# A change to a kernel

A Trainium2 kernel in raw Bass. Each change is traced through the code before it is run; then its result is given, and at the end why.

## The inputs

From the reference program:

~~~python
kernel_name = 'mk_conv_attn_hybrid_d2_conv_nhwc768_r4_b21587'
~~~

The reference program's inputs, by name, type and shape:

~~~text
x: float32 [16, 16, 16, 192]
L0_conv_W1: float32 [48, 192]
L0_conv_b1: float32 [48]
L0_conv_W2: float32 [192, 48]
L0_conv_b2: float32 [192]
L1_attn_Wq: float32 [192, 192]
L1_attn_bq: float32 [192]
L1_attn_Wk: float32 [192, 16]
L1_attn_bk: float32 [16]
L1_attn_Wv: float32 [192, 16]
L1_attn_bv: float32 [16]
L1_ffn_gate_w: float32 [8, 192]
L1_ffn_gate_bank: float32 [8, 192, 384]
L1_ffn_up_bank: float32 [8, 192, 384]
L1_ffn_down_bank: float32 [8, 384, 192]
~~~

## The kernel

This version passes the check below. Parts that the changes do not touch are left out, as marked.

~~~python
from contextlib import ExitStack
import concourse.bass as bass
from concourse import mybir
F32 = mybir.dt.float32
F32R = mybir.dt.float32r
I32 = mybir.dt.int32
ALU = mybir.AluOpType
ACT = mybir.ActivationFunctionType
AX = mybir.AxisListType
P = 128
IMAGES, SIDE, C = 16, 16, 192
SEQ = SIDE * SIDE
TOKENS = IMAGES * SEQ
DH = 48
DP = 64
# ... lines 16 to 22 stand in the diff
QUADS = TILES // QT
HT, HR = 2, 4
LAG = 3
LAG_OUT = LAG + 1
RING = 2
XR = 12
AHEAD = 7
AT_ONCE = 3
YR = XR
SR = PADS = 4
TILES_USED = 2 * TOKENS // P + EXPERTS - 1
TILES_MAX = -(-TILES_USED // XR) * XR
GC = C + CB
ROW = GC + 8
EARLY = (QUADS - 2) * QT
EPS = 1e-5
SCALE = HD ** -0.5
def quad(i, s):
    return RING * i + s
def turned(i, r):
    return i + r // RING, r % RING
def made(n):
    return n + 1 + RING
def freed(n):
    return n + 1
def bcast(ap, axis, n):
    v = ap.unsqueeze(axis)
    shape = list(v.shape)
    shape[axis] = n
    return v.broadcast_to(shape)
def program(nc, x, xT, w1, w2, lowpass, wqkv, cos, sin, gate, wgu, down, tri, ident, iotas, ytab, out):
# ... lines 54 to 56 left out
    with ExitStack() as whole:
        def keep(name, shape, dt=F32):
            return whole.enter_context(nc.sbuf_tensor(name, shape, dt))
        wa_hi = keep("wa_hi", [P, EXPERTS, 2 * HID], F32R)
        wa_lo = keep("wa_lo", [P, EXPERTS, 2 * HID], F32R)
        wb_hi = keep("wb_hi", [P, EXPERTS, 2 * HID], F32R)
        wb_lo = keep("wb_lo", [P, EXPERTS, 2 * HID], F32R)
        wd = keep("wd", [P, EXPERTS, 3, 2, C], F32R)
# ... lines 65 to 68 left out
        xs = keep("xs", [P, TILES, C])
        shift, rstd = keep("shift", [P, TILES]), keep("rstd", [P, TILES])
        lg = keep("lg", [P, TILES, EXPERTS])
        wqa, wqb = keep("wqa", [P, QW]), keep("wqb", [CB + 1, QW])
        gate_w = keep("gate_w", [P, 6 * EXPERTS])
        cos_t, sin_t = keep("cos_t", [P, QT, 24]), keep("sin_t", [P, QT, 24])
        tables = [(dst[:, 2 * h:2 * h + 2, :], src.rearrange("(h p) d -> p h d", p=P))
                  for dst, src in ((cos_t, cos), (sin_t, sin)) for h in range(2)]
        later = [(wqa[:], wqkv[0:P, :]), (wqb[:], wqkv[P:C + 1, :]), (gate_w[:], gate)] + tables
        down_in = whole.enter_context(nc.semaphore("down_in"))
        conv_phase(nc, xs, shift, rstd, x_tiles, xT, w1, w2, lowpass, wgu, wa_hi, wa_lo, wb_hi, wb_lo, ytab, eye, ident,
                   later, down, wd, down_in)
        scattered = [whole.enter_context(nc.semaphore(f"scattered{s}")) for s in range(SR)]
        with ExitStack() as middle:
            choice = [middle.enter_context(nc.sbuf_tensor(n, [P, TILES, EXPERTS], F32)) for n in ("pr", "m1", "m2", "both", "gates", "desc")]
            attention_phase(nc, xs, shift, rstd, eye, wqa, wqb, cos_t, sin_t, gate_w, rows, row_tiles, wd, down_in, lg, choice, iotas[1], out, wa_hi)
            routing_phase(nc, lg, choice, tri, iotas, row_tiles, idx_map, tile_exp, switch, out, scattered)
        expert_phase(nc, eye, rows, out, wa_hi, wa_lo, wb_hi, wb_lo, wd, idx_map, tile_exp, switch, scattered)
class Scope:
    def __init__(self, nc, stack, phase):
        self.nc, self.stack, self.phase = nc, stack, phase
    def sb(self, name, shape, dt=F32):
        return self.stack.enter_context(self.nc.sbuf_tensor(f"{self.phase}_{name}", shape, dt))
    def ps(self, name, shape):
        return self.stack.enter_context(self.nc.psum_tensor(f"{self.phase}_{name}", shape, F32))
    def sem(self, name):
        return self.stack.enter_context(self.nc.semaphore(f"{self.phase}_{name}"))
def conv_phase(nc, xs, shift, rstd, x_tiles, xT, w1, w2, lowpass, wgu, wa_hi, wa_lo, wb_hi, wb_lo, ytab, eye, ident,
               later, down, wd, down_in):
    with ExitStack() as stack:
        a = Scope(nc, stack, "conv")
        w1a, w1b = a.sb("w1a", [P, P]), a.sb("w1b", [CB + 1, P])
        w2s = a.sb("w2s", [P, C])
# ... lines 102 to 109 left out
        w2_hi, w2_lo = a.sb("w2_hi", [P, C], F32R), a.sb("w2_lo", [P, C], F32R)
# ... lines 111 to 132 left out
        with nc.Block() as block:
            @block.sync
            def _(sp):
                sp.wait_ge(wide, 2)
                sp.dma_start(w1a[:, 0:DH], w1[0:P, :]).then_inc(w1_in, 16)
                sp.dma_start(w1b[:, 0:DH], w1[P:C + 1, :]).then_inc(w1_in, 16)
                def load(i, s):
                    q = quad(i, s)
                    sp.wait_ge(w1_done, freed(q))
                    sp.dma_start(xta[:, s, :], xT[0:P, bass.ts(q, QT * P)]).then_inc(xt_in[s], 16)
                    sp.dma_start(xtb[0:CB, s, :], xT[P:C, bass.ts(q, QT * P)]).then_inc(xt_in[s], 16)
                def load_rows(i, s):
                    at = bass.ts(quad(i, s), QT)
                    sp.dma_start(xs[:, at, :], x_tiles[:, at, :]).then_inc(x_in[s], 16)
                def load_weights(i, s):
                    q = quad(i, s)
                    sp.wait_ge(lo_done, freed(q))
                    sp.wait_ge(lob_done, freed(q))
                    sp.dma_start(stage[:, s, 0], wgu[0:P, q, :]).then_inc(stage_in[s], 16)
                    for k in range(2):
                        sp.dma_start(stage[k * CB:(k + 1) * CB, s, 1], wgu[P:C, q, :]).then_inc(stage_in[s], 16)
# ... lines 154 to 164 left out
                with sp.Fori(1, QUADS // RING) as i:
                    for s in range(RING):
                        load(i, s)
                        load_rows(i, s)
                        load_weights(*turned(i, s - 1))
                load_weights(QUADS // RING - 1, 1)
                for dst, src in later:
                    sp.dma_start(dst, src).then_inc(later_in, 16)
                for e in range(EXPERTS):
                    sp.dma_start(wd[:, e, :, 1, :].bitcast(F32),
                                 down[e].rearrange("(k p) c -> p k c", p=P)).then_inc(down_in, 16)
                sp.wait_ge(later_in, 16 * len(later))
            @block.tensor
            def _(pe):
# ... lines 179 to 183 left out
                def in_product(i, s):
                    q = quad(i, s)
                    pe.wait_ge(xt_in[s], 32 * i + 32)
                    pe.wait_ge(gelu_done, freed(q))
                    for t in range(QT):
                        at = ps_w1[:, s, t * P:(t + 1) * P]
                        nc.tensor.matmul(at, xta[:, s, bass.ts(t, P)], w1a[:], start=True, stop=False)
                        last = nc.tensor.matmul(at, xtb[:, s, bass.ts(t, P)], w1b[:], start=False, stop=True)
                    last.then_inc(w1_done, 1)
                def lowpass_product(i, s):
                    q = quad(i, s)
                    pe.wait_ge(g_lo_done, made(q))
                    pe.wait_ge(abs_done, freed(q))
# ... lines 197 to 202 left out
                def out_product(i, s):
                    q = quad(i, s)
                    pe.wait_ge(yt_lo_done, made(q))
                    pe.wait_ge(added, freed(q))
                    for m in range(2):
                        for h in range(2):
                            at = ps_c[:, s, m, h * C:(h + 1) * C]
                            both = yt_hl[:, s, m, bass.ts(h, P)]
# ... lines 211 to 217 left out
                with pe.Fori(1, QUADS // RING) as i:
# ... lines 219 to 224 left out
                last = QUADS // RING - 1
# ... lines 226 to 229 left out
            def _(act):
# ... lines 231 to 235 left out
                nc.scalar.activation(lp_hi[:], lp[:], ACT.Copy)
                nc.scalar.activation(w2_hi[:], w2s[:], ACT.Copy).then_inc(const_hi_done, 1)
                def gelu(i, s):
                    q = quad(i, s)
                    act.wait_ge(w1_done, made(q))
                    act.wait_ge(fft_done, freed(q))
                    act.wait_ge(g_lo_done, freed(q))
# ... lines 243 to 246 left out
                    nc.scalar.activation(g_hi[:, s], g[:, s], ACT.Copy).then_inc(gelu_done, 1)
                def magnitude(i, s):
                    q = quad(i, s)
                    act.wait_ge(fft_done, made(q))
                    act.wait_ge(w2_done, freed(q))
                    act.wait_ge(yt_lo_done, freed(q))
                    nc.scalar.activation(yt[:, s, :], ps_f[:, s, 0:SEQ], ACT.Abs, bias=y_bias[:, 0:1])
                    for m in range(2):
                        b = slice(DP * m, DP * (m + 1))
                        ins = nc.scalar.activation(yt_hl[b, s, m, :], ps_f[b, s, 0:SEQ], ACT.Abs, bias=y_bias[b, 0:1])
                    ins.then_inc(abs_done, 1)
                def split(i, s):
                    act.wait_ge(stage_in[s], 48 * i + 48)
                    nc.scalar.activation(wa_hi[:, quad(i, s), :], stage[:, s, 0], ACT.Copy)
                    nc.scalar.activation(wb_hi[:, quad(i, s), :], stage[:, s, 1], ACT.Copy).then_inc(hi_done, 1)
# ... lines 262 to 264 left out
                split(0, 0)
                with act.Fori(1, QUADS // RING) as i:
                    gelu(i, 0)
                    magnitude(i - 1, 1)
                    split(i - 1, 1)
                    gelu(i, 1)
                    magnitude(i, 0)
                    split(i, 0)
                last = QUADS // RING - 1
                magnitude(last, 1)
                split(last, 1)
            @block.gpsimd
            def _(pool):
# ... lines 278 to 285 left out
                def split(i, s):
                    q = quad(i, s)
                    pool.wait_ge(hi_done, made(q))
                    pool.sem_inc(pool_turn, 1)
                    nc.gpsimd.tensor_tensor(wa_lo[:, q, :], stage[:, s, 0], wa_hi[:, q, :].bitcast(F32),
                                            ALU.subtract).then_inc(lo_done, 1)
                def deviation(i, s):
                    row_deviation(nc, pool, quad(i, s), s, mv, vtmp, minus, half, shift, rstd, mv_done, eps_done,
                                  pow_done, mean_done, dev_done, pool_turn)
                split(0, 0)
                with pool.Fori(1, QUADS // RING) as i:
                    split(i - 1, 1)
                    deviation(i - 1, 0)
                    split(i, 0)
                    deviation(i - 1, 1)
                last = QUADS // RING - 1
                split(last, 1)
# ... lines 303 to 305 left out
            def _(dve):
# ... lines 307 to 316 left out
                def finish(i, s):
                    q = quad(i, s)
                    dve.wait_ge(x_in[s], 16 * i + 16)
                    dve.wait_ge(w2_done, made(q))
                    for m in range(2):
                        at = xs[:, bass.ts(2 * q + m, 2), :]
                        ins = nc.vector.tensor_tensor(
                            at, ps_c[:, s, m, 0:2 * C].rearrange("p (h c) -> p h c", h=2), at, ALU.add)
                    ins.then_inc(added, 1)
                    row_statistics(nc, dve, q, s, xs, stats, mv, added, stats_done, mv_done, pow_done, mean_done, dve_turn)
# ... lines 327 to 330 left out
                def g_low(i, s):
                    q = quad(i, s)
                    dve.wait_ge(gelu_done, made(q))
                    dve.wait_ge(fft_done, freed(q))
                    nc.vector.tensor_tensor(g_lo[:, s], g[:, s], g_hi[:, s].bitcast(F32),
                                            ALU.subtract).then_inc(g_lo_done, 1)
                def yt_low(i, s):
                    q = quad(i, s)
                    dve.wait_ge(abs_done, made(q))
                    dve.wait_ge(w2_done, freed(q))
                    for m in range(2):
                        b, o = slice(DP * m, DP * (m + 1)), slice(DP * (1 - m), DP * (2 - m))
                        ins = nc.vector.tensor_tensor(yt_hl[o, s, m, :], yt[b, s], yt_hl[b, s, m, :].bitcast(F32),
                                                      ALU.subtract)
                    ins.then_inc(yt_lo_done, 1)
                def split(i, s):
                    q = quad(i, s)
                    dve.wait_ge(hi_done, made(q))
                    nc.vector.tensor_tensor(wb_lo[:, q, :], stage[:, s, 1], wb_hi[:, q, :].bitcast(F32),
                                            ALU.subtract).then_inc(lob_done, 1)
# ... lines 351 to 353 left out
                split(0, 0)
                with dve.Fori(1, QUADS // RING) as i:
# ... lines 356 to 358 left out
                    split(i - 1, 1)
# ... lines 360 to 362 left out
                    split(i, 0)
                last = QUADS // RING - 1
# ... lines 365 to 367 left out
                split(last, 1)
def row_statistics(nc, dve, q, s, xs, stats, mv, written, stats_done, mv_done, pow_done, mean_done, dve_turn):
    dve.wait_ge(written, made(q))
    dve.sem_inc(dve_turn, 1)
    for t in range(QT):
        ins = nc.vector.bn_stats(stats[:, s, t, :], xs[:, QT * q + t, :])
    ins.then_inc(stats_done, 1)
    dve.wait_ge(stats_done, made(q))
    dve.wait_ge(pow_done, freed(q))
    dve.wait_ge(mean_done, freed(q))
    dve.sem_inc(dve_turn, 1)
    for t in range(QT):
        ins = nc.vector.bn_aggr(mv[:, s, t, :], stats[:, s, t, :])
    ins.then_inc(mv_done, 1)
def row_deviation(nc, pool, q, s, mv, vtmp, minus, half, shift, rstd, mv_done, eps_done, pow_done, mean_done,
                  dev_done, pool_turn):
    pool.wait_ge(mv_done, made(q))
    pool.sem_inc(pool_turn, 1)
    nc.gpsimd.tensor_scalar(vtmp[:, s, :], mv[:, s, :, 1], EPS, None, ALU.add).then_inc(eps_done, 1)
    nc.gpsimd.tensor_scalar(minus[:, s, :], mv[:, s, :, 0], -1.0, None, ALU.mult).then_inc(mean_done, 1)
    pool.wait_ge(eps_done, made(q))
    pool.sem_inc(pool_turn, 1)
    nc.gpsimd.tensor_tensor(rstd[:, bass.ts(q, QT)], vtmp[:, s, :], half[:, 0:1].broadcast_to([P, QT]),
                            ALU.pow).then_inc(pow_done, 1)
    pool.wait_ge(pow_done, made(q))
    pool.wait_ge(mean_done, made(q))
# ... lines 394 to 405 stand in the diff
        ins = nc.scalar.activation(dst[:, t, :], xs[:, at, :], ACT.Identity, bias=shift[:, bass.ds(at, 1)],
                                   scale=rstd[:, bass.ds(at, 1)])
    return ins
def transposes(nc, src, eye, bank_a, bank_b):
    for t in range(QT):
        nc.tensor.transpose(bank_a[:, bass.ts(t, P)], src[:, t, 0:P], eye[:])
        ins = nc.tensor.transpose(bank_b[0:CB, bass.ts(t, P)], src[:, t, P:C], eye[:])
    return ins
def attention_phase(nc, xs, shift, rstd, eye, wqa, wqb, cos_t, sin_t, gate_w, rows, row_tiles, wd, down_in, lg, choice, desc_table, out, wa_hi):
    pr, desc = choice[0], choice[5]
    with ExitStack() as stack:
        a = Scope(nc, stack, "attn")
# ... lines 418 to 424 stand in the diff
        score, diff = a.sb("score", [P, RING, QT * HEADS]), a.sb("diff", [P, RING, QT * HEADS])
        ex, den = a.sb("ex", [P, RING, QT * HEADS]), a.sb("den", [P, RING, QT * HEADS])
        rec, wt = a.sb("rec", [P, RING, QT * HEADS]), a.sb("wt", [P, RING, QT * HEADS])
        stats, mv = a.sb("stats", [P, RING, QT, 6]), a.sb("mv", [P, RING, QT, 2])
        vtmp, half = a.sb("vtmp", [P, RING, QT]), a.sb("half", [P, 1])
        minus = a.sb("minus", [P, RING, QT])
        zero = a.sb("zero", [P, ROW])
# ... lines 432 to 441 stand in the diff
        pv_done, res_done = a.sem("pv_done"), a.sem("res_done")
        stats_done, mv_done = a.sem("stats_done"), a.sem("mv_done")
        eps_done, pow_done, mean_done = (a.sem(n) for n in ("eps_done", "pow_done", "mean_done"))
        dev_done = a.sem("dev_done")
        hi_done, pool_turn, dve_turn = a.sem("hi_done"), a.sem("pool_turn"), a.sem("dve_turn")
        desc_in, early_chain = a.sem("desc_in"), a.sem("early_chain")
        early_less, early_ex, early_chosen, early_gates = (a.sem(n) for n in ("early_less", "early_ex", "early_chosen", "early_gates"))
        xr_done, rtr_done, rev_done = a.sem("xr_done"), a.sem("rtr_done"), a.sem("rev_done")
        rows_out = [a.sem(f"rows_out{s}") for s in range(RING)]
        base_out = [a.sem(f"base_out{s}") for s in range(RING)]
        out_tiles = out[0:TOKENS, :].rearrange("(t p) c -> p t c", p=P)
        last = QUADS // RING - 1
        with nc.Block() as block:
            @block.sync
            def _(sp):
# ... lines 457 to 459 left out
                sp.wait_ge(filled, 2)
                sp.dma_start(rows[TOKENS:TOKENS + P, :], zero[:]).then_inc(stored, 16)
                def store(i, s):
                    q = quad(i, s)
                    sp.wait_ge(xr_done, made(q))
                    sp.dma_start(row_tiles[:, bass.ts(q, QT), 0:C], xr[:, s]).then_inc(rows_out[s], 16)
                    sp.dma_start(row_tiles[:, bass.ts(q, QT), C:GC], xr[:, s, :, P:C]).then_inc(rows_out[s], 16)
                    sp.wait_ge(res_done, made(q))
                    sp.dma_start(out_tiles[:, bass.ts(q, QT), :], xs[:, bass.ts(q, QT), :]).then_inc(base_out[s], 16)
                with sp.Fori(0, QUADS // RING) as i:
                    for s in range(RING):
                        store(i, s)
                sp.wait_ge(stored, 16)
                for s in range(RING):
                    sp.wait_ge(rows_out[s], 32 * (QUADS // RING + 1))
# ... lines 475 to 483 stand in the diff
                def turn(i, s):
                    q = quad(i, s)
# ... lines 486 to 539 stand in the diff
                    q = quad(i, s)
# ... lines 541 to 559 stand in the diff
                    nc.scalar.activation(ex[:, s], diff[:, s], ACT.Exp, scale=SCALE).then_inc(ex_done, 1)
                def split(e):
                    nc.scalar.activation(wd[:, e, :, 0, :], wd[:, e, :, 1, :].bitcast(F32), ACT.Copy).then_inc(hi_done, 1)
                def norm_route(i, s):
                    q = quad(i, s)
                    act.wait_ge(rows_out[s], 32 * i + 32)
# ... lines 566 to 587 stand in the diff
            @block.gpsimd
            def _(pool):
                for c in (pow_done, eps_done, mean_done, dev_done, kk_done, pv_done):
                    pool.sem_inc(c, RING)
                nc.gpsimd.memset(zero[:], 0.0).then_inc(filled, 1)
                nc.gpsimd.memset(half[:], -0.5).then_inc(filled, 1)
                pool.wait_ge(filled, 2)
                nc.gpsimd.memset(xb[CB:CB + 1, :, :], 1.0).then_inc(bias_row, 1)
# ... lines 596 to 606 stand in the diff
                    nc.gpsimd.tensor_tensor(kc[:], kr[:, :, 0:HD], cos_t[:, :, 0:HD], ALU.mult)
                    nc.gpsimd.tensor_tensor(kd[:], kr[:, :, 8:8 + HD], sin_t[:, :, 0:HD], ALU.mult).then_inc(rope_step, 1)
                    pool.wait_ge(rope_step, 3 * q + 3)
                    nc.gpsimd.tensor_tensor(kk[:, s], kc[:], kd[:], ALU.subtract).then_inc(kk_done, 1)
                def split(e):
                    pool.wait_ge(hi_done, e + 1)
                    pool.sem_inc(pool_turn, 1)
                    low = wd[:, e, :, 1, :]
                    nc.gpsimd.tensor_tensor(low, low.bitcast(F32), wd[:, e, :, 0, :].bitcast(F32), ALU.subtract)
# ... lines 616 to 633 stand in the diff
                    if n + 1 < QUADS:
                        rotate_key(*turned(0, n + 1))
# ... lines 636 to 660 stand in the diff
                    nc.vector.tensor_reduce(score[:, s], prod[:].rearrange("p t h d -> p (t h) d"), AX.X,
                                            ALU.add).then_inc(score_done, 1)
                    dve.wait_ge(score_done, made(q))
                    nc.vector.tensor_tensor(diff[:, s], score[:, s], score[:, s], ALU.subtract).then_inc(diff_done, 1)
                def weights(i, s):
                    q = quad(i, s)
                    dve.wait_ge(ex_done, made(q))
                    nc.vector.tensor_scalar(den[:, s], ex[:, s], float(HEADS), None, ALU.mult).then_inc(den_done, 1)
                    dve.wait_ge(den_done, made(q))
                    nc.vector.reciprocal(rec[:, s], den[:, s]).then_inc(rec_done, 1)
                    dve.wait_ge(rec_done, made(q))
                    dve.wait_ge(pv_done, freed(q))
                    nc.vector.tensor_tensor(wt[:, s], den[:, s], rec[:, s], ALU.mult).then_inc(wt_done, 1)
                def residual(i, s):
# ... lines 675 to 693 stand in the diff
                for s in range(RING):
                    scores(last, s)
                    residual(last - 1 + s, 1 - s)
                    weights(last, s)
                residual(last, 1)
                steps = [0]
                def then(ins):
                    ins.then_inc(early_chain, 1)
# ... lines 702 to 708 stand in the diff
                work.append(free[:, 2 * n:2 * n + 12 * EARLY].rearrange("p (k t) -> p k t", k=12))
                choose_experts(nc, dve, then, lg, choice, work, slice(0, EARLY), early_less, early_ex, early_chosen, early_gates)
def choose_experts(nc, dve, then, lg, choice, work, at, diff_done, ex_done, chosen, gates_done):
    pr, m1, m2, both, gates, desc = choice
    tmp, tmp2, red = work
    tt2, ts = nc.vector.tensor_tensor, nc.vector.tensor_scalar
    def reduce(dst, src, op):
        then(nc.vector.tensor_reduce(dst, src, AX.X, op))
    def over(ap):
        return bcast(ap, 2, EXPERTS)
    mx, sm, rs, p1, f1, p2, f2, dn, rd, g1, g2 = (red[:, k, :] for k in range(11))
    reduce(mx, lg[:, at], ALU.max)
    tt2(lg[:, at], lg[:, at], over(mx), ALU.subtract).then_inc(diff_done, 1)
    dve.wait_ge(ex_done, 1)
    reduce(sm, pr[:, at], ALU.add)
    then(nc.vector.reciprocal(rs, sm))
    then(tt2(pr[:, at], pr[:, at], over(rs), ALU.mult))
    reduce(p1, pr[:, at], ALU.max)
    then(tt2(tmp[:], pr[:, at], over(p1), ALU.is_equal))
    then(tt2(tmp2[:], tmp[:], desc[:, at], ALU.mult))
    reduce(f1, tmp2[:], ALU.max)
    then(tt2(m1[:, at], desc[:, at], over(f1), ALU.is_equal))
    then(nc.vector.scalar_tensor_tensor(out=tmp[:], in0=m1[:, at], scalar=-2.0, in1=pr[:, at],
                                        op0=ALU.mult, op1=ALU.add))
    reduce(p2, tmp[:], ALU.max)
    then(tt2(tmp2[:], tmp[:], over(p2), ALU.is_equal))
    then(tt2(tmp[:], tmp2[:], desc[:, at], ALU.mult))
    reduce(f2, tmp[:], ALU.max)
    then(tt2(m2[:, at], desc[:, at], over(f2), ALU.is_equal))
    tt2(both[:, at], m1[:, at], m2[:, at], ALU.add).then_inc(chosen, 1)
    then(tt2(dn, p1, p2, ALU.add))
    then(ts(dn, dn, 1e-8, None, ALU.add))
    then(nc.vector.reciprocal(rd, dn))
    tt2(g1, p1, rd, ALU.mult)
    then(tt2(g2, p2, rd, ALU.mult))
    tt2(tmp[:], m1[:, at], over(g1), ALU.mult)
    then(tt2(tmp2[:], m2[:, at], over(g2), ALU.mult))
    tt2(gates[:, at], tmp[:], tmp2[:], ALU.add).then_inc(gates_done, 1)
def routing_phase(nc, lg, choice, tri, iotas, row_tiles, idx_map, tile_exp, switch, out, scattered):
    E, T = EXPERTS, TILES
    pr, m1, m2, both, gates, desc = choice
    with ExitStack() as stack:
        a = Scope(nc, stack, "route")
        trit = a.sb("trit", [P, P])
        ones, zero = a.sb("ones", [P, P]), a.sb("zero", [P, C])
# ... lines 754 to 759 left out
        base = lg
# ... lines 761 to 775 left out
        diff_done, ex_done = a.sem("diff_done"), a.sem("ex_done")
# ... lines 777 to 780 left out
        with nc.Block() as block:
            @block.sync
            def _(sp):
                for dst, src in consts:
                    sp.dma_start(dst[:], src).then_inc(consts_in, 16)
# ... lines 786 to 799 left out
            def _(act):
                act.wait_ge(diff_done, 1)
                nc.scalar.activation(pr[:, EARLY:T], lg[:, EARLY:T], ACT.Exp).then_inc(ex_done, 1)
                act.wait_ge(consts_in, 16 * len(consts))
                def token_at(i, s):
                    q = HR * i + s
                    act.wait_ge(hot_done, q + 1)
                    for k in range(2):
                        for t in range(HT):
                            ins = nc.scalar.activation(hot_a[:, s, k, t, :], hot_j[:, s, k, t, :], ACT.Copy,
                                                       scale=idp[:, k, bass.ds(HT * q + t, 1)])
                    ins.then_inc(hot_a_done, 1)
# ... lines 812 to 815 left out
            def _(pe):
# ... lines 817 to 820 left out
                flat = both[:].rearrange("p t e -> p (t e)")
                nc.tensor.matmul(ps_p[:, 0:T * E], trit[:], flat, start=True, stop=True)
                nc.tensor.matmul(ps_t[:, 0:T * E], ones[:], flat, start=True, stop=True).then_inc(counted, 1)
                for q in range(TILES // HT):
                    s = q % HR
                    pe.wait_ge(hot_a_done, q + 1)
                    for k in range(2):
                        for t in range(HT):
                            ins = nc.tensor.matmul(ps_m[:, 0:TILES_MAX], hot_b[:, s, k, t, :], hot_a[:, s, k, t, :],
                                                   start=(q + k + t == 0), stop=(q + k + t == TILES // HT - 1 + HT))
                    ins.then_inc(map_done, 1)
            @block.vector
            def _(dve):
                count = [0]
                def then(ins):
                    ins.then_inc(chain, 1)
                    count[0] += 1
                    dve.wait_ge(chain, count[0])
                tt2, ts = nc.vector.tensor_tensor, nc.vector.tensor_scalar
                def reduce(dst, src, op):
                    then(nc.vector.tensor_reduce(dst, src, AX.X, op))
                choose_experts(nc, dve, then, lg, choice, [v[:, EARLY:T] for v in (tmp, tmp2)] + [red[:, :, EARLY:T]],
                               slice(EARLY, T), diff_done, ex_done, chosen, gates_done)
# ... lines 844 to 847 left out
                then(nc.vector.tensor_tensor_scan(inc[:].rearrange(flat), first[:].rearrange(flat),
                                                  tot[:].rearrange(flat), 0.0, ALU.mult, ALU.add))
                then(ts(ce[:], inc[:, :, T - 1], float(P - 1), None, ALU.add))
                tt2(tot[:], inc[:], tot[:], ALU.subtract)
                then(nc.vector.tensor_copy(cei[:], ce[:]))
                then(ts(cei[:], cei[:], 7, None, ALU.arith_shift_right))
                then(nc.vector.tensor_copy(ce[:], cei[:]))
                then(nc.vector.tensor_tensor_scan(cum[:], ones[:, 0:E], ce[:], 0.0, ALU.mult, ALU.add))
                then(tt2(start[:], cum[:], ce[:], ALU.subtract))
                stt = nc.vector.scalar_tensor_tensor
                then(stt(out=tot[:], in0=bcast(start[:], 2, T), scalar=float(P), in1=tot[:], op0=ALU.mult, op1=ALU.add))
                then(tt2(base[:], ps_p[:, 0:T * E].rearrange("p (t e) -> p t e", e=E),
                         tot[:].rearrange("p e t -> p t e"), ALU.add))
                tt2(tmp[:], m1[:], base[:], ALU.mult)
                then(tt2(tmp2[:], m2[:], base[:], ALU.mult))
                nc.vector.tensor_reduce(pos[:, 0, :], tmp[:], AX.X, ALU.add)
                reduce(pos[:, 1, :], tmp2[:], ALU.add)
                then(nc.vector.tensor_copy(posi[:], pos[:]))
                ts(keyi[:, 0], posi[:], 7, None, ALU.arith_shift_right)
                then(ts(keyi[:, 1], posi[:], P - 1, None, ALU.bitwise_and))
                then(nc.vector.tensor_copy(keyb[:], keyi[:]))
                def hot(i, s):
                    q = HR * i + s
                    dve.wait_ge(map_done, q + 1)
                    keys = keyb[:, :, :, bass.ts(q, HT)]
                    tt2(hot_b[:, s], bcast(bcast(io[:], 1, HT), 1, 2), bcast(keys[:, 1], 3, P), ALU.is_equal)
                    tt2(hot_j[:, s], bcast(bcast(io[:, 0:TILES_MAX], 1, HT), 1, 2), bcast(keys[:, 0], 3, TILES_MAX),
# ... lines 875 to 878 left out
                then(tt2(ge[:], bcast(io[:, 0:TILES_MAX], 2, E), bcast(cum[:], 1, TILES_MAX), ALU.is_ge))
                reduce(e_j[:], ge[:], ALU.add)
                ts(tile_exp[:], e_j[:], float(E - 1), None, ALU.min)
                tt2(e_d[:, 1:TILES_MAX], e_j[:, 1:TILES_MAX], e_j[:, 0:TILES_MAX - 1], ALU.not_equal)
                then(nc.vector.memset(e_d[:, 0:1], 0.0))
                ts(switch[:], e_d[:], 16.0, None, ALU.mult)
# ... lines 885 to 890 left out
def expert_phase(nc, eye, rows, out, wa_hi, wa_lo, wb_hi, wb_lo, wd, idx_map, tile_exp, switch, scattered):
    with ExitStack() as stack:
# ... lines 893 to 912 left out
        with nc.Block() as block:
            @block.gpsimd
            def _(pool):
                def gather(j):
                    slot = j % XR
                    nc.gpsimd.indirect_dma_start(
                        xt[:, slot, :], None, rows.ap(),
                        bass.IndirectOffsetOnAxis(ap=idx_map[:, j, 0:1], axis=0)).then_inc(gathered[slot], 16)
                def scatter(j):
                    pool.wait_ge(y_done, made(j))
                    pool.wait_ge(clear, j + 1)
                    nc.gpsimd.indirect_dma_start(
                        out, bass.IndirectOffsetOnAxis(ap=idx_map[:, j, 1:2], axis=0),
                        y[:, j % YR, :], None, compute_op=ALU.add).then_inc(scattered[j % SR], 16)
# ... lines 927 to 935 left out
            def _(pe):
# ... lines 937 to 955 left out
                def turn_h(i, r):
# ... lines 957 to 959 left out
                    for k in range(3):
                        ins = nc.tensor.transpose(ps_h[:, bass.ts(k, P)], hid[:, s, bass.ts(k, P)], eye[:])
                    ins.then_inc(ht_done, 1)
                def down_product(r, e):
                    s = r % RING
                    both, first = ps_y[:, s, 0:2 * C], ps_y[:, s, 0:C]
                    for k in range(3):
# ... lines 967 to 971 left out
                        ins = nc.tensor.matmul(both, hi, halves, start=(k == 0), stop=(k == 2))
                        if k < 2:
                            nc.tensor.matmul(first, lo, high, start=False, stop=False)
                    ins.then_inc(y_mm, 1)
# ... lines 976 to 994 left out
                def keep_busy(n):
                    for _ in range(n):
                        nc.tensor.matmul(ps_g[:, 0, 0:HID], wa_hi[:, 0, 0:P], wa_hi[:, 0, 0:HID], start=True, stop=True)
# ... lines 998 to 1016 left out
            def _(act):
                for c in (x_hi_done, silu_done, h_hi_done, weighed):
                    act.sem_inc(c, RING)
                def x_high(i, r):
                    j, s = XR * i + r, r % RING
                    act.wait_ge(xt_done, made(j))
                    nc.scalar.activation(x_hi[:, s, :], ps_x[:, 0:2 * P], ACT.Copy).then_inc(x_hi_done, 1)
# ... lines 1024 to 1027 left out
                def h_high(i, r):
                    j, s = XR * i + r, r % RING
                    act.wait_ge(ht_done, made(j))
                    nc.scalar.activation(h_hi[:, s, :], ps_h[:, 0:HID], ACT.Copy).then_inc(h_hi_done, 1)
                def weigh(i, r):
# ... lines 1033 to 1035 left out
                    nc.scalar.activation(yy[:, s].rearrange("p h c -> p (h c)"), ps_y[:, s, 0:2 * C], ACT.Copy,
                                         scale=xt[:, slot, bass.ds(GC + e, 1)]).then_inc(weighed, 1)
# ... lines 1038 to 1065 left out
            def _(dve):
# ... lines 1067 to 1072 left out
                nc.vector.tensor_tensor(may_meet[:, 1:TILES_MAX], above[:, 1:TILES_MAX],
                                        switch[0:1, 1:TILES_MAX], ALU.mult).then_inc(meet_done, 1)
# ... lines 1075 to 1081 left out
                def hidden(i, r):
# ... lines 1083 to 1085 left out
                    nc.vector.tensor_tensor(hid[:, s, :], ps_u[:, s, 0:HID], sg[:, s, :], ALU.mult).then_inc(hid_done, 1)
# ... lines 1087 to 1091 left out
                def add_parts(i, r, wait=True):
# ... lines 1093 to 1096 left out
                    nc.vector.tensor_tensor(y[:, r % YR, :], yy[:, s, 0], yy[:, s, 1], ALU.add).then_inc(y_done, 1)
# ... lines 1098 to 1140 left out
def kernel(**inputs):
# ... lines 1142 to 1174 left out
    gate_w = get["L1_ffn_gate_w"].T
# ... lines 1176 to 1203 left out
~~~

## The check

Each version is built for the chip and then run in the instruction-level simulator with its race detector on. The run must end, and the outputs must be finite and agree with the reference within bounds. A version can fail by a data race, a semaphore race, a deadlock, NaN or inf, wrong values, a read of memory that it has not written, or a refusal by the build. The simulator fills memory that was never written with NaN and refuses most reads of bytes that still belong to an earlier tile.

## Change 1, to the kernel above

~~~diff
--- before.py
+++ after.py
@@ -16,7 +16,6 @@
 CB = C - P
 HEADS, HD = 12, 16
 QW = C + 3 * HD
-KC, VC = C, C + 2 * HD
 EXPERTS, HID = 8, 384
 TILES = TOKENS // P
 QT = 4
@@ -394,12 +393,6 @@
     pool.sem_inc(pool_turn, 1)
     nc.gpsimd.tensor_tensor(shift[:, bass.ts(q, QT)], minus[:, s, :], rstd[:, bass.ts(q, QT)],
                             ALU.mult).then_inc(dev_done, 1)
-def normalise(nc, q, xs, shift, rstd, dst):
-    for t in range(QT):
-        at = QT * q + t
-        ins = nc.vector.tensor_scalar(dst[:, t, :], xs[:, at, :], rstd[:, bass.ds(at, 1)],
-                                      shift[:, bass.ds(at, 1)], ALU.mult, ALU.add)
-    return ins
 def normalise_on_scalar(nc, q, xs, shift, rstd, dst):
     for t in range(QT):
         at = QT * q + t
@@ -418,7 +411,7 @@
         xn, xr = a.sb("xn", [P, RING, QT, C]), a.sb("xr", [P, RING, QT, C])
         xa, xb = a.sb("xa", [P, RING, QT * P]), a.sb("xb", [CB + 1, RING, QT * P])
         ra = a.sb("ra", [P, 6 * P])
-        qkv = a.sb("qkv", [P, RING, QT, QW])
+        kv, pv = a.sb("kv", [P, RING, QT, QW - C]), a.sb("pv", [P, QT, C])
         ka, kb, kr = a.sb("ka", [P, QT, 24]), a.sb("kb", [P, QT, 24]), a.sb("kr", [P, QT, 24])
         kc, kd, kk = a.sb("kc", [P, QT, HD]), a.sb("kd", [P, QT, HD]), a.sb("kk", [P, RING, QT, HD])
         prod = a.sb("prod", [P, QT, HEADS, HD])
@@ -432,10 +425,10 @@
         ps_a, ps_b = a.ps("ps_a", [P, 512]), a.ps("ps_b", [CB, 512])
         ps_ra, ps_rb = a.ps("ps_ra", [P, 512]), a.ps("ps_rb", [P, 512])
         ps_q = a.ps("ps_q", [P, RING, 2, 512])
-        ps_lg = slice(2 * QW, 2 * QW + QT * EXPERTS)
         stored, filled, bias_row = a.sem("stored"), a.sem("filled"), a.sem("bias_row")
         xn_done, tr_done, ev_done = a.sem("xn_done"), a.sem("tr_done"), a.sem("ev_done")
-        qkv_done, cp_done, kk_done = a.sem("qkv_done"), a.sem("cp_done"), a.sem("kk_done")
+        proj_done, kv_done, kk_done = a.sem("proj_done"), a.sem("kv_done"), a.sem("kk_done")
+        lg_mm_done, lg_done = a.sem("lg_mm_done"), a.sem("lg_done")
         rope_step = a.sem("rope_step")
         prod_done, score_done, diff_done = a.sem("prod_done"), a.sem("score_done"), a.sem("diff_done")
         ex_done, den_done, rec_done, wt_done = a.sem("ex_done"), a.sem("den_done"), a.sem("rec_done"), a.sem("wt_done")
@@ -475,9 +468,8 @@
                     sp.wait_ge(base_out[s], 16 * (QUADS // RING))
             @block.tensor
             def _(pe):
-                pe.sem_inc(tr_done, RING)
-                pe.sem_inc(rtr_done, RING)
-                pe.sem_inc(qkv_done, RING)
+                for c in (tr_done, rtr_done, proj_done, lg_mm_done):
+                    pe.sem_inc(c, RING)
                 def keep_busy(bank, n):
                     for _ in range(n):
                         nc.tensor.matmul(bank[:, 0:HID], wa_hi[:, 0, 0:P], wa_hi[:, 0, 0:HID], start=True, stop=True)
@@ -486,54 +478,60 @@
                     pe.wait_ge(xn_done, made(q))
                     pe.wait_ge(ev_done, q + RING)
                     transposes(nc, xn[:, s], eye, ps_a, ps_b).then_inc(tr_done, 1)
+                def project(i, s):
+                    q = quad(i, s)
+                    pe.wait_ge(prod_done, freed(q))
+                    pe.wait_ge(kv_done, freed(q))
+                    pe.wait_ge(ev_done, made(q))
+                    for t in range(QT):
+                        at = ps_q[:, s, t // 2, (t % 2) * QW:(t % 2 + 1) * QW]
+                        nc.tensor.matmul(at, xa[:, s, bass.ts(t, P)], wqa[:], start=True, stop=False)
+                        ins = nc.tensor.matmul(at, xb[:, s, bass.ts(t, P)], wqb[:], start=False, stop=True)
+                    ins.then_inc(proj_done, 1)
                 def turn_route(i, s):
                     q = quad(i, s)
                     pe.wait_ge(rev_done, q + RING)
-                    keep_busy(ps_ra, 5)
+                    pe.wait_ge(lg_done, q + RING)
                     pe.wait_ge(xr_done, made(q))
                     flat = xr[:, s].rearrange("p t c -> p (t c)")
                     for k in range(6):
                         bank = ps_ra[:, bass.ts(k, P)] if k < 4 else ps_rb[:, bass.ts(k - 4, P)]
                         ins = nc.tensor.transpose(bank, flat[:, bass.ts(k, P)], eye[:])
                     ins.then_inc(rtr_done, 1)
-                def products(i, s, project=True, route=True):
-                    q = quad(i, s)
-                    pe.wait_ge(cp_done, freed(q))
-                    if project:
-                        keep_busy(ps_q[:, s, 0], 5)
-                        pe.wait_ge(ev_done, made(q))
-                        for t in range(QT):
-                            at = ps_q[:, s, t // 2, (t % 2) * QW:(t % 2 + 1) * QW]
-                            nc.tensor.matmul(at, xa[:, s, bass.ts(t, P)], wqa[:], start=True, stop=False)
-                            ins = nc.tensor.matmul(at, xb[:, s, bass.ts(t, P)], wqb[:], start=False, stop=True)
-                    if route:
-                        pe.wait_ge(rev_done, made(q - LAG_OUT))
-                        for h in range(2):
-                            pair = ps_q[:, s, 0, bass.ds(ps_lg.start + 2 * h * EXPERTS, 2 * EXPERTS)]
-                            for k in range(3):
-                                ins = nc.tensor.matmul(pair, ra[:, bass.ts(3 * h + k, P)], gate_w[:, bass.ts(k, 2 * EXPERTS)],
-                                                       start=(k == 0), stop=(k == 2))
-                    ins.then_inc(qkv_done, 1)
+                def logits(i, s):
+                    q = quad(i, s)
+                    pe.wait_ge(rev_done, made(q))
+                    for h in range(2):
+                        pair = ps_rb[:, bass.ds(2 * P + 2 * h * EXPERTS, 2 * EXPERTS)]
+                        for k in range(3):
+                            ins = nc.tensor.matmul(pair, ra[:, bass.ts(3 * h + k, P)], gate_w[:, bass.ts(k, 2 * EXPERTS)],
+                                                   start=(k == 0), stop=(k == 2))
+                    ins.then_inc(lg_mm_done, 1)
                 keep_busy(ps_ra, 8)
                 turn(0, 0)
                 pe.wait_ge(bias_row, 1)
+                keep_busy(ps_ra, 5)
                 for n in range(QUADS + LAG_OUT):
-                    products(*turned(0, n), project=n < QUADS, route=n >= LAG_OUT)
+                    if n < QUADS:
+                        project(*turned(0, n))
                     if n + 1 < QUADS:
                         turn(*turned(0, n + 1))
+                    if n >= LAG_OUT:
+                        logits(*turned(0, n - LAG_OUT))
                     if 0 <= n - LAG < QUADS:
                         turn_route(*turned(0, n - LAG))
             @block.scalar
             def _(act):
-                act.sem_inc(ev_done, RING)
-                act.sem_inc(xr_done, RING)
-                act.sem_inc(rev_done, RING)
-                act.sem_inc(cp_done, RING)
-                act.sem_inc(ex_done, RING)
+                for c in (ev_done, xr_done, rev_done, kv_done, lg_done, ex_done, xn_done):
+                    act.sem_inc(c, RING)
+                def norm(i, s):
+                    q = quad(i, s)
+                    act.wait_ge(tr_done, freed(q))
+                    normalise_on_scalar(nc, q, xs, shift, rstd, xn[:, s]).then_inc(xn_done, 1)
                 def out_of_psum(i, s):
                     q = quad(i, s)
                     act.wait_ge(tr_done, made(q))
-                    act.wait_ge(qkv_done, freed(q))
+                    act.wait_ge(proj_done, freed(q))
                     nc.scalar.activation(xa[:, s, :], ps_a[:], ACT.Copy)
                     nc.scalar.activation(xb[0:CB, s, :], ps_b[:], ACT.Copy).then_inc(ev_done, 1)
                 def route_out_of_psum(i, s):
@@ -541,19 +539,20 @@
                     act.wait_ge(rtr_done, made(q))
                     nc.scalar.activation(ra[:, 0:4 * P], ps_ra[:], ACT.Copy)
                     nc.scalar.activation(ra[:, 4 * P:6 * P], ps_rb[:, 0:2 * P], ACT.Copy).then_inc(rev_done, 1)
-                def copy_products(i, s, project=True, route=True):
-                    q = quad(i, s)
-                    act.wait_ge(qkv_done, made(q))
-                    if project:
-                        act.wait_ge(prod_done, freed(q))
-                        act.wait_ge(res_done, freed(q))
-                        for h in range(2):
-                            ins = nc.scalar.activation(qkv[:, s, 2 * h:2 * h + 2, :],
-                                                       ps_q[:, s, h, 0:2 * QW].rearrange("p (t c) -> p t c", t=2), ACT.Copy)
-                    if route:
-                        ins = nc.scalar.activation(lg[:, bass.ts(q - LAG_OUT, QT), :],
-                                                   ps_q[:, s, 0, ps_lg].rearrange("p (t e) -> p t e", t=QT), ACT.Copy)
-                    ins.then_inc(cp_done, 1)
+                def copy_key_value(i, s):
+                    q = quad(i, s)
+                    act.wait_ge(proj_done, made(q))
+                    act.wait_ge(pv_done, freed(q))
+                    for h in range(2):
+                        ins = nc.scalar.activation(kv[:, s, 2 * h:2 * h + 2, :],
+                                                   ps_q[:, s, h, 0:2 * QW].rearrange("p (t c) -> p t c", t=2)[:, :, C:QW], ACT.Copy)
+                    ins.then_inc(kv_done, 1)
+                def copy_logits(i, s):
+                    q = quad(i, s)
+                    act.wait_ge(lg_mm_done, made(q))
+                    nc.scalar.activation(lg[:, bass.ts(q, QT), :],
+                                         ps_rb[:, bass.ds(2 * P, QT * EXPERTS)].rearrange("p (t e) -> p t e", t=QT),
+                                         ACT.Copy).then_inc(lg_done, 1)
                 def exponential(i, s):
                     q = quad(i, s)
                     act.wait_ge(diff_done, made(q))
@@ -566,22 +565,31 @@
                     act.wait_ge(rtr_done, freed(q))
                     act.wait_ge(dev_done, made(q))
                     normalise_on_scalar(nc, q, xs, shift, rstd, xr[:, s]).then_inc(xr_done, 1)
+                norm(0, 0)
+                norm(0, 1)
+                act.wait_ge(down_in, 16 * EXPERTS)
+                for e in range(2):
+                    split(e)
                 out_of_psum(0, 0)
-                act.wait_ge(down_in, 16 * EXPERTS)
-                for e in range(EXPERTS):
+                for e in range(2, 4):
                     split(e)
                 for n in range(QUADS + LAG_OUT):
-                    copy_products(*turned(0, n), project=n < QUADS, route=n >= LAG_OUT)
-                    if LAG <= n < QUADS:
-                        norm_route(*turned(0, n - LAG))
+                    if n < QUADS:
+                        copy_key_value(*turned(0, n))
+                    if n + 2 < QUADS:
+                        norm(*turned(0, n + 2))
                     if n + 1 < QUADS:
                         out_of_psum(*turned(0, n + 1))
+                    if n >= LAG_OUT:
+                        copy_logits(*turned(0, n - LAG_OUT))
                     if 0 <= n - LAG < QUADS:
                         route_out_of_psum(*turned(0, n - LAG))
                     if n < QUADS:
                         exponential(*turned(0, n))
-                    if QUADS - 1 <= n < QUADS + RING:
+                    if 0 <= n - RING < QUADS:
                         norm_route(*turned(0, n - RING))
+                    if n < 4:
+                        split(4 + n)
                     if n == EARLY // QT + LAG_OUT - 1:
                         act.wait_ge(early_less, 1)
                         nc.scalar.activation(pr[:, 0:EARLY], lg[:, 0:EARLY], ACT.Exp).then_inc(early_ex, 1)
@@ -596,11 +604,11 @@
                 pool.wait_ge(bias_row, 1)
                 def rotate_key(i, s):
                     q = quad(i, s)
-                    pool.wait_ge(cp_done, made(q))
+                    pool.wait_ge(kv_done, made(q))
                     pool.wait_ge(prod_done, freed(q))
                     pool.sem_inc(pool_turn, 1)
-                    nc.gpsimd.tensor_tensor(ka[:], qkv[:, s, :, KC:KC + 24], cos_t[:], ALU.mult)
-                    nc.gpsimd.tensor_tensor(kb[:], qkv[:, s, :, KC + 8:KC + 32], sin_t[:], ALU.mult).then_inc(rope_step, 1)
+                    nc.gpsimd.tensor_tensor(ka[:], kv[:, s, :, 0:24], cos_t[:], ALU.mult)
+                    nc.gpsimd.tensor_tensor(kb[:], kv[:, s, :, 8:32], sin_t[:], ALU.mult).then_inc(rope_step, 1)
                     pool.wait_ge(rope_step, 3 * q + 1)
                     nc.gpsimd.tensor_tensor(kr[:], ka[:], kb[:], ALU.add).then_inc(rope_step, 1)
                     pool.wait_ge(rope_step, 3 * q + 2)
@@ -616,18 +624,19 @@
                 def weigh_value(i, s):
                     q = quad(i, s)
                     pool.wait_ge(wt_done, made(q))
+                    pool.wait_ge(res_done, q + RING)
                     pool.sem_inc(pool_turn, 1)
                     w = wt[:, s].rearrange("p (t h) -> p t h", t=QT)
                     for h in range(2):
                         t = slice(2 * h, 2 * h + 2)
-                        ins = nc.gpsimd.tensor_tensor(qkv[:, s, t, 0:C].rearrange("p t (h d) -> p t h d", h=HEADS),
+                        ins = nc.gpsimd.tensor_tensor(pv[:, t, :].rearrange("p t (h d) -> p t h d", h=HEADS),
                                                       bcast(w[:, t, :], 3, HD),
-                                                      bcast(qkv[:, s, t, VC:VC + HD], 2, HEADS), ALU.mult)
+                                                      bcast(kv[:, s, t, 2 * HD:3 * HD], 2, HEADS), ALU.mult)
                     ins.then_inc(pv_done, 1)
                 def deviation(i, s):
                     row_deviation(nc, pool, quad(i, s), s, mv, vtmp, minus, half, shift, rstd, mv_done, eps_done,
                                   pow_done, mean_done, dev_done, pool_turn)
-                for e in range(EXPERTS - 3):
+                for e in range(3):
                     split(e)
                 rotate_key(0, 0)
                 for n in range(QUADS):
@@ -636,25 +645,23 @@
                     weigh_value(*turned(0, n))
                     if n:
                         deviation(*turned(0, n - 1))
-                    if n < 3:
-                        split(EXPERTS - 3 + n)
+                    if n < EXPERTS - 3:
+                        split(3 + n)
                 deviation(last, 1)
             @block.vector
             def _(dve):
-                for c in (xn_done, prod_done, score_done, diff_done, den_done, rec_done, wt_done, res_done,
+                for c in (prod_done, score_done, diff_done, den_done, rec_done, wt_done, res_done,
                           stats_done, mv_done):
                     dve.sem_inc(c, RING)
-                def norm(i, s):
-                    q = quad(i, s)
-                    dve.wait_ge(tr_done, freed(q))
-                    normalise(nc, q, xs, shift, rstd, xn[:, s]).then_inc(xn_done, 1)
                 def scores(i, s):
                     q = quad(i, s)
+                    dve.wait_ge(proj_done, made(q))
                     dve.wait_ge(kk_done, made(q))
                     for h in range(2):
                         t = slice(2 * h, 2 * h + 2)
+                        both = ps_q[:, s, h, 0:2 * QW].rearrange("p (t c) -> p t c", t=2)
                         ins = nc.vector.tensor_tensor(
-                            prod[:, t], qkv[:, s, t, 0:C].rearrange("p t (h d) -> p t h d", h=HEADS),
+                            prod[:, t], both[:, :, 0:C].rearrange("p t (h d) -> p t h d", h=HEADS),
                             bcast(kk[:, s, t, :], 2, HEADS), ALU.mult)
                     ins.then_inc(prod_done, 1)
                     dve.wait_ge(prod_done, made(q))
@@ -675,19 +682,15 @@
                     q = quad(i, s)
                     dve.wait_ge(pv_done, made(q))
                     at = xs[:, bass.ts(q, QT), :]
-                    nc.vector.tensor_tensor(at, at, qkv[:, s, :, 0:C], ALU.add).then_inc(res_done, 1)
+                    nc.vector.tensor_tensor(at, at, pv[:], ALU.add).then_inc(res_done, 1)
                     row_statistics(nc, dve, q, s, xs, stats, mv, res_done, stats_done, mv_done, pow_done, mean_done, dve_turn)
-                norm(0, 0)
-                norm(0, 1)
                 for n in range(RING):
-                    norm(1, n)
                     scores(0, n)
                     if n:
                         residual(0, n - 1)
                     weights(0, n)
                 with dve.Fori(1, last) as i:
                     for s in range(RING):
-                        norm(i + 1, s)
                         scores(i, s)
                         residual(i - 1 + s, 1 - s)
                         weights(i, s)
@@ -702,7 +705,7 @@
                     steps[0] += 1
                     dve.wait_ge(early_chain, steps[0])
                 dve.wait_ge(desc_in, 16)
-                dve.wait_ge(cp_done, made(EARLY // QT + LAG_OUT - 1))
+                dve.wait_ge(lg_done, made(EARLY // QT - 1))
                 n = EARLY * EXPERTS
                 free = prod[:].rearrange("p t h d -> p (t h d)")
                 work = [free[:, k * n:k * n + n].rearrange("p (t e) -> p t e", e=EXPERTS) for k in range(2)]
~~~

### Trace

1. Diff walk.
 - KC, VC and `normalise` go.
 - `qkv` becomes `kv` [P,2,4,48] and `pv` [P,4,192].
 - `ps_lg` goes; `qkv_done`/`cp_done` become `proj_done`, `kv_done`, `lg_mm_done`, `lg_done`.
 - PE: `products` splits into `project` (ps_q) and `logits` (ps_rb columns 256:320); `keep_busy` leaves the loop.
 - ACT: `norm` arrives, `copy_products` becomes `copy_key_value` and `copy_logits`, and the splits are spread out.
 - Pool: reads `kv`, writes `pv`, waits `res_done`; splits are rescheduled.
 - DVE: `norm` leaves, `scores` reads PSUM, `residual` reads `pv`, and the early wait is on `lg_done`.

2. Names and counts. C=192, QW=240, QUADS=8, RING=2, last=3. Every ring semaphore starts at 2, so `made(q)`=q+3 means item q is done, `freed(q)`=q+1 means item q-2 is done, and `q + RING` means item q-1 is done. Is each new counter seeded once, by its incrementing engine? PE seeds tr, rtr, proj, lg_mm; ACT seeds ev, xr, rev, kv, lg, ex, xn; `xn_done` leaves the DVE list. Each counter has one producer. No removed name survives in the printed lines; lines 457 to 459 are the attention phase's left-out ones, and they sit on the sync queue.

3. Shapes and legality. Old key columns C..C+24 and C+8..C+32 become 0:24 and 8:32; the value at C+32 becomes `2 * HD:3 * HD`, 32:48. `copy_key_value` reads `[:, :, C:QW]`, [P,2,48], into `kv[:, s, 2h:2h+2, :]`, the same shape. Pool touches kv, wt and pv, all SBUF. DVE `scores` reads `both[:, :, 0:C]` from PSUM and kk from SBUF; the Trainium skill's PSUM page allows one PSUM tensor input to a Vector instruction, so this is legal. SBUF shrinks: 7680 bytes per partition go and 1536+3072 come. PSUM stays at eight banks.

4. Question: do ACT and DVE meet in one ps_q bank? Two engines reading one bank and quadrant at once collide, per the PSUM page. ACT reads ps_q[s,h] columns 192:240 of each tile and DVE columns 0:192, in the same bank. `scores` waits `kk_done` made(q); `rotate_key` waits `kv_done` made(q), which ACT's second copy increments, its queue being FIFO. So DVE starts after ACT has finished. PE rewrites the slot after `prod_done` freed(q) and `kv_done` freed(q): for q=2, both at 3, meaning scores(0) and copy(0) are complete. For q=7 they are 8, items 5. No pair overlaps.

5. Question: does ps_rb, now shared by transposes (0:256) and logits (256:320), collide or lose bits? Order on PE at trip n: logits(n-4), turn_route(n-3). At n=4, logits(0) waits `rev_done` 3, which follows ACT's read of ps_rb 0:256. It increments `lg_mm_done` to 3; ACT copies and makes `lg_done` 3. turn_route(1) waits `rev_done` 3 and `lg_done` 3 before writing either bank. At n=11, logits(7) waits rev 10 and nothing follows. Each h group closes before the next `start=True`, so cleared bits hurt no open sum. Clear.

6. `ra` is single. route_out_of_psum(1) rewrites it after `rtr_done` 4; turn_route(1) itself waited `lg_done` of item 0, whose matmuls had read ra. Ordered. The gate slice `ts(k,16)` fits 48 columns and ra blocks 3h+k reach 5.

7. `pv` has one slot. weigh_value(q) waits `res_done` q+2: q=0 needs the seed, q=1 needs 3, residual(0). residual(q) waits `pv_done` made(q). The WAR that `RING` slots used to cover is closed by that new wait. `kv[s]`: copy(q) waits `pv_done` freed(q), so weigh_value(q-2) has read it; rotate_key(q-2) precedes that through kk, scores, ex and wt. Both readers are covered.

8. `norm` on ACT. It writes xn[s] after `tr_done` freed(q), when transposes of q-2 have read it; turn(q) waits `xn_done` made(q). It reads xs, shift and rstd of quad q; the later writers residual(q) and deviation(q) come after proj, kk and pv of the same q, downstream of xn. The values come from the conv phase's Block; its tail lines are left out, and the removed Vector version likewise took Pool-written shift and rstd with no attention semaphore.

9. Deadlock, first trips. ACT: norm(0), norm(1), splits 0,1, out_of_psum(0): tr 3 from turn(0), which needs xn 3. Splits 2,3. Pool: splits 0 to 2 need hi_done 3, met. PE project(0) needs ev 3. n=0: copy(0) gives kv 3; norm(2) needs tr 3; out_of_psum(1) needs tr 4, from turn(1) with ev 3. exponential(0) needs scores(0), from rotate_key(0). Then split(4).
 n=1: copy(1), then exponential(1) needs rotate_key(1), Pool's trip 0, with kv 4. Pool then does weigh_value(0) and split(3), hi 4, present.
 n=2: copy(2) waits pv 3, weigh_value(0): done without needing kv(2). exponential(2) needs rotate_key(2), Pool trip 1. norm_route(0) needs dev 3: Pool trip 1 runs weigh_value(1), needing res 3; DVE issues residual(0) before weights(1), so no cycle.

10. Middle trip n=4: ACT copy(4) needs project(4), prod 5 from scores(2). out_of_psum(5) needs turn(5), ev 7 from out_of_psum(4). copy_logits(0) needs logits(0), rev 3 from n=3. route_out(1) needs turn_route(1): xr 4 from norm_route(1) at n=3 and lg 3 just made. norm_route(2) needs dev 5: Pool trip 3 does rotate_key(4), weigh_value(3), deviation(2); weigh_value(3) needs weights(3) and residual(2), which precede it on DVE. Its rows_out wait of 64 needs store(0), already fed. Pool splits 4 to 7 follow at trips 1 to 4, each after its ACT split at trips 0 to 3.

11. Last trips. n=9: copy_logits(5) makes lg_done 8; route_out(6); norm_route(7) needs deviation(7), after residual(7), DVE's last. DVE then waits `made(5)`=8, met before ACT waits `early_less`. The early reduction touches lg tiles 0:24, while copies 6 and 7 at n=10, 11 write 24:32. No cycle and no overlap.

12. DVE neighbours without norm: prod, score, den, rec and mv each keep their own waits (`score_done`, `den_done`, `rec_done`, `stats_done`), so no order hung on the removed instructions. PE's extra `keep_busy(ps_ra, 5)` runs before any ACT read of that bank, which first waits `rtr_done` 3.

13. Weighing. No fault was found. The riskiest access is DVE's direct PSUM read of queries beside ACT's read of keys in the same bank, closed by `dve.wait_ge(kk_done, made(q))` through `pool.wait_ge(kv_done, made(q))`. The shared ps_rb is closed by `pe.wait_ge(lg_done, q + RING)`. The forecast is a pass; the remaining doubt lies in the unprinted conv tail.

Verdict before the run: it passes the check (chance of passing: 88 in 100).

### Result

The version passed the check. It also gave the right result on a Trainium2 chip.

## Why change 1 passed

A near version failed with a data race:

~~~text
PsumBankConflict: PSUM bank conflict (core 0): Activation READ(attn_ps_rb) and the earlier PE WRITE(attn_ps_rb) both use PSUM bank 3, partitions 0-31, and nothing orders them: the earlier instruction is PE instruction #295 and engine Activation is only synchronized with PE instructions through #289.
Prior Instruction I-1108 :  PE Matmult out=[dt.float32@attn_ps_rb_set+272:[[512, 128], [1, 16]]] in=[dt.float32@gate_w_set+32:[[48, 128], [1, 16]], dt.float32@attn_ra_set+640:[[1536, 128], [1, 128]]] start_tensor_calc=False stop_tensor_calc=True tile_size=(128, 128) tile_position=(0, 0)  update:S[attn_lg_mm_done]++1
[cut]
~~~

From that version to this one (the hunks that bear on the fault; 4 others are left out):

~~~diff
--- before.py
+++ after.py
@@ -493,4 +492,5 @@
                     q = quad(i, s)
                     pe.wait_ge(rev_done, q + RING)
+                    pe.wait_ge(lg_done, q + RING)
                     pe.wait_ge(xr_done, made(q))
                     flat = xr[:, s].rearrange("p t c -> p (t c)")
@@ -518,8 +517,8 @@
                     if n + 1 < QUADS:
                         turn(*turned(0, n + 1))
+                    if n >= LAG_OUT:
+                        logits(*turned(0, n - LAG_OUT))
                     if 0 <= n - LAG < QUADS:
                         turn_route(*turned(0, n - LAG))
-                    if n >= LAG_OUT:
-                        logits(*turned(0, n - LAG_OUT))
             @block.scalar
             def _(act):
@@ -539,7 +538,6 @@
                     q = quad(i, s)
                     act.wait_ge(rtr_done, made(q))
-                    act.wait_ge(lg_mm_done, freed(q))
-                    nc.scalar.activation(ra[:, s, 0:4 * P], ps_ra[:], ACT.Copy)
-                    nc.scalar.activation(ra[:, s, 4 * P:6 * P], ps_rb[:, 0:2 * P], ACT.Copy).then_inc(rev_done, 1)
+                    nc.scalar.activation(ra[:, 0:4 * P], ps_ra[:], ACT.Copy)
+                    nc.scalar.activation(ra[:, 4 * P:6 * P], ps_rb[:, 0:2 * P], ACT.Copy).then_inc(rev_done, 1)
                 def copy_key_value(i, s):
                     q = quad(i, s)
@@ -583,10 +581,10 @@
                     if n + 1 < QUADS:
                         out_of_psum(*turned(0, n + 1))
+                    if n >= LAG_OUT:
+                        copy_logits(*turned(0, n - LAG_OUT))
                     if 0 <= n - LAG < QUADS:
                         route_out_of_psum(*turned(0, n - LAG))
                     if n < QUADS:
                         exponential(*turned(0, n))
-                    if n >= LAG_OUT:
-                        copy_logits(*turned(0, n - LAG_OUT))
                     if 0 <= n - RING < QUADS:
                         norm_route(*turned(0, n - RING))
~~~

The weak place is `ps_rb`. PE writes the route transposes to columns 0:256 and the logits to 256:288 (two pairs of 16), and ACT reads both ranges. The PSUM page makes TensorE writes beside ScalarE reads collide per bank and quadrant, even at disjoint columns.

Here PE issues `logits(n-4)` before `turn_route(n-3)`, and `turn_route` waits `pe.wait_ge(lg_done, q + RING)`. ACT's `route_out_of_psum(q)` waits `rtr_done` made(q) and follows `copy_logits(q-1)` on its queue. Logits q-1 are therefore complete and copied before ACT reads the bank again. Logits q then wait `rev_done` made(q).

The near version issued `turn_route(n-3)` first and had no `lg_done` wait there. Besides `rtr_done` made(q), `route_out_of_psum(q)` waited only `lg_mm_done` freed(q), which is item q-2, so logits q-1 could still be writing.

The named write, at +272 with `ra` +640 and `gate_w` +32, is slot 0, h=1, k=2, the last of six logits matmuls. PE #289 is six before #295, so it is likely the last transpose, whose `rtr_done` was all ACT knew. The message does not show the ACT instruction; `route_out_of_psum` of the following quad is the likely one. Separate columns did not separate the bank: the write is at +272, while `route_out_of_psum` reads `ps_rb[:, 0:2 * P]`.

The trace in hindsight. Step 5 decided it: it put `logits(n-4)` before `turn_route(n-3)` on PE and closed the bank with `rev_done` 3 and `lg_done` 3 at n=4; both recount correctly. Steps 1 and 5 misstate the logits' columns as 256:320: `2 * P + 2 * h * EXPERTS` with a width of `2 * EXPERTS` gives 256:288, which changes nothing in the ordering. Step 13 ranked the `ps_q` sharing above `ps_rb`, whereas the near failure lies in `ps_rb`; step 5 had closed that too. Steps 2 and 8 touched left-out lines (the attention sync lines and the conv tail), and step 10's "already fed" for the `rows_out` wait of 64 relies on a seed that is not printed. The pass settles these doubts for the simulator, and the chip run gave the right result.

To carry over. When two producers' results share a PSUM bank, check for each evacuating read that every other matmul into that bank that may be in flight, including a previous item's queued behind the one waited for, is ordered against it; a wait lagging by the ring depth or separate columns does not do it.
